# Binary convolution and layer norm block followed by FFT-based spectral filter mixing

A Trainium2 kernel in raw Bass, and a series of changes to it. Each change is traced through the code, then its result is given.

The kernel runs in phases; `norm_and_convolve` handles 16 image pairs and `mix_frequencies` 32 frequency units, each with two input slots and a `two_by_two` loop that unrolls the first and last body around a `Fori`. In `norm_and_convolve` the tensor engine centres, transposes and convolves each pair and transforms the previous pair in `step1`, while ScalarE empties all of PSUM but `p_rt`, VectorE computes statistics and reads `p_rt` and GPSIMD does elementwise products and sums. The two banks of `p_cen` serve both the centering matmuls and `step1`, and `z_saved`, which starts at 8 and gains 8 per `save_z`, guards them. In `mix_frequencies` 36 chunks per unit pass through a ring of six PSUM banks, with ScalarE copying even chunks and VectorE odd ones. All engines and DMAs are ordered by explicit semaphore counts.

## The inputs

The reference program's inputs, by name, type and shape:

~~~text
x: float32 [32, 64, 56, 56]
L0_conv_weight: float32 [64, 64, 3, 3]
L0_conv_gamma: float32 [64]
L0_conv_beta: float32 [64]
L0_conv_bn_mean: float32 [64]
L0_conv_bn_var: float32 [64]
L0_ffn_sigma: float32 [16]
L0_ffn_phi: float32 [2048, 16]
L0_ffn_M_u: float32 [4, 3, 64, 64]
L0_ffn_M_phi_plus: float32 [4, 16, 64, 64]
L0_ffn_M_phi_minus: float32 [4, 16, 64, 64]
L0_ffn_log_weights: float32 [4]
L0_ffn_gumbel: float32 [4]
~~~

## The kernel

This version passes the check below. Parts that the changes do not touch are left out, as marked.

~~~python
from contextlib import ExitStack
import numpy as np
import concourse.bass as bass
from concourse import mybir
F32 = mybir.dt.float32
BF16 = mybir.dt.bfloat16
I32 = mybir.dt.int32
ALU = mybir.AluOpType
ACT = mybir.ActivationFunctionType
AX = mybir.AxisListType.X
NIMG, CH, HGT, WID = 32, 64, 56, 56
TOK = HGT * WID
NBR = 4
KF, KU = 16, 3
PHI_LEN = 2048
NFFT = 4096
NA = 32
NB = TOK // NA
NSLOT = 64
NALPHA = 32
NROW = 2 * NSLOT
NUNIT = NSLOT // 2
NF = 2 * NALPHA
NK = 2 * KF + KU
KI = 64
KROWS = KI + NK
NPAIR = NIMG // 2
ZCOLS = NIMG * CH + NK
CROWS = 8
NCONV = HGT // CROWS
CW = CROWS * WID
ACH = 4
NTOK = NA // ACH
TW = ACH * 2 * CH
MASKG = 8
NMASK = NA // MASKG
RSQRT_MAGIC = 0x5F3759DF
NEWTON = 3
def slot_frequencies(s):
    if s:
        return [s + 128 * al for al in range(NALPHA)]
    return [128 * al for al in range(16)] + [64 + 128 * al for al in range(16)]
# ... lines 43 to 101 left out
def rsqrt_steps(nc, link, y, v, t0, t1):
    link(nc.vector.tensor_scalar(t0.bitcast(I32), v.bitcast(I32), 1, None, ALU.logical_shift_right))
    link(nc.vector.tensor_scalar(y.bitcast(I32), t0.bitcast(I32), -1.0, float(RSQRT_MAGIC), ALU.mult, ALU.add))
    for _ in range(NEWTON):
        link(nc.vector.tensor_tensor(t0, y, y, ALU.mult))
        link(nc.vector.scalar_tensor_tensor(t1, t0, -0.5, v, ALU.mult, ALU.mult))
        link(nc.vector.scalar_tensor_tensor(y, t1, 1.5, y, ALU.add, ALU.mult))
RSQRT_STEPS = 2 + 3 * NEWTON
def two_by_two(eng, count, body):
    body(0, 0, 1)
    with eng.Fori(0, (count - 2) // 2) as h:
        body(2 * h + 1, 1, h + 1)
        body(2 * h + 2, 0, h + 2)
    body(count - 1, (count - 1) % 2, (count - 1) // 2 + 1)
def after_wait(eng, sem):
    eng.sem_inc(sem, 1)
def is_first(n):
    return isinstance(n, int) and n == 0
def prepare(nc, ctx, d, keep):
    with ExitStack() as own:
        def sb(name, shape, dt=F32):
            return own.enter_context(nc.sbuf_tensor(name, shape, dt))
        def sem(name):
            return own.enter_context(nc.semaphore(name))
# ... lines 126 to 142 left out
        p_w = own.enter_context(nc.psum_tensor("p_w", [128, 4, 512], F32))
        p_f = own.enter_context(nc.psum_tensor("p_f", [128, 4, 512], F32))
# ... lines 145 to 152 left out
        def _(sp):
            for h in range(2):
                half = slice(CH * h, CH * h + CH)
                sp.dma_start(w_raw[half, :], d["weight"].rearrange("o i h w -> o (i h w)")).then_inc(loaded["conv"], 16)
                for n, name in enumerate(("gamma", "beta", "bn_mean", "bn_var")):
                    sp.dma_start(bn[half, n:n + 1], d[name].rearrange("(o a) -> o a", a=1)).then_inc(loaded["bn"], 16)
            sp.dma_start(keep["ident"][:], d["c_ident"]).then_inc(loaded["const"], 16)
            sp.dma_start(keep["center"][:], d["c_center"]).then_inc(loaded["const"], 16)
            sp.dma_start(phi[:], d["phi"].rearrange("(b a) k -> b a k", a=NA)).then_inc(loaded["phi"], 16)
            sp.dma_start(sig[:, 0, :], d["sigma"].partition_broadcast(KI)).then_inc(loaded["phi"], 16)
            sp.dma_start(sgn_a[:], d["c_sign_a"]).then_inc(loaded["phi"], 16)
            sp.dma_start(mix[:, 0:4], d["log_weights"].partition_broadcast(128)).then_inc(loaded["mix"], 16)
            sp.dma_start(mix[:, 4:8], d["gumbel"].partition_broadcast(128)).then_inc(loaded["mix"], 16)
            sp.dma_start(s1[:], d["c_step1"]).then_inc(loaded["mask"], 16)
            sp.dma_start(s2[:], d["c_step_last"]).then_inc(loaded["mask"], 16)
            sp.dma_start(mask_col[:], d["c_mask_col"]).then_inc(loaded["mask"], 16)
            sp.dma_start(mask_row[:].rearrange("p g i b -> p (g i b)"), d["c_mask_row"]).then_inc(loaded["mask"], 16)
            sp.wait_ge(m_zeroed, 1)
            for i in range(NBR):
                if i >= 2:
                    sp.wait_ge(m_used, i - 1)
                for at in (0, KI):
                    for row, n, src in ((0, KF, d["M_plus"]), (KF, KF, d["M_minus"]), (2 * KF, KU, d["M_u"])):
                        sp.dma_start(m_raw[at + row:at + row + n, i % 2, :],
                                     src[i].rearrange("k d e -> k (d e)")).then_inc(m_loaded[i % 2], 16)
            sp.wait_ge(filt_saved, 4)
            sp.dma_start(d["z"][:, :, NIMG * CH:ZCOLS], filt_z[:]).then_inc(filt_stored, 16)
            sp.wait_ge(filt_stored, 16)
        @block.gpsimd
        def _(pool):
            nc.gpsimd.memset(m_raw[:], 0.0).then_inc(m_zeroed, 1)
            nc.gpsimd.memset(sig[:, 1, :], 0.25).then_inc(zeroed, 1)
            pool.wait_ge(zeroed, 1)
            pool.wait_ge(loaded["phi"], 48)
            nc.gpsimd.tensor_tensor(sig[:, 2, :], sig[:, 0, :], sig[:, 1, :], ALU.pow).then_inc(pow_done, 1)
            nc.gpsimd.memset(keep["mt"][:], 0.0).then_inc(m_zeroed, 1)
            nc.gpsimd.memset(keep["pad"][:], 0.0).then_inc(m_zeroed, 1)
            nc.gpsimd.memset(keep["vmov"][:], 0.0).then_inc(m_zeroed, 1)
        @block.scalar
        def _(act):
            act.wait_ge(loaded["conv"], 32)
            act.wait_ge(step, 1)
            for h in range(2):
                half = slice(CH * h, CH * h + CH)
                nc.scalar.activation(w_diag[half, :, half], w_raw[half, :].rearrange("o (i t) -> o t i", t=9),
                                     ACT.Sign).then_inc(signed, 1)
            act.wait_ge(exp_in, 1)
            nc.scalar.activation(mix[:, 12:16], mix[:, 12:16], ACT.Exp).then_inc(exp_done, 1)
        @block.tensor
        def _(pe):
            pe.wait_ge(loaded["const"], 32)
            pe.wait_ge(signed, 2)
            for t in range(9):
                mm = nc.tensor.transpose(p_w[:, t // 4, 128 * (t % 4):128 * (t % 4) + 128], w_diag[:, t, :],
                                         keep["ident"][:])
            mm.then_inc(turned, 1)
            pe.wait_ge(filt_ready, 1)
            for c in range(4):
                nc.tensor.matmul(p_f[:, c, 0:8 * NK], s1[0:KI, :], filt[:, 8 * c:8 * c + 8, :],
                                 start=True, stop=True).then_inc(filt_dft, 1)
        @block.vector
        def _(dve):
            n = [0]
            def link(ins):
                n[0] += 1
                ins.then_inc(step, 1)
                dve.wait_ge(step, n[0])
# ... lines 220 to 240 left out
            link(nc.vector.tensor_copy(keep["conv_w"][:].rearrange("p t o -> p (t o)"),
                                       p_w[:, 0:3, :].rearrange("p a b -> p (a b)")[:, 0:9 * 128]))
            dve.wait_ge(loaded["mix"], 32)
            link(nc.vector.tensor_tensor(mix[:, 8:12], mix[:, 0:4], mix[:, 4:8], ALU.add))
            link(nc.vector.tensor_reduce(mix[:, 16:17], mix[:, 8:12], AX, ALU.max))
            nc.vector.tensor_scalar(mix[:, 12:16], mix[:, 8:12], mix[:, 16:17], None, ALU.subtract).then_inc(exp_in, 1)
            dve.wait_ge(exp_done, 1)
            link(nc.vector.tensor_reduce(mix[:, 17:18], mix[:, 12:16], AX, ALU.add))
# ... lines 249 to 293 left out
def norm_and_convolve(nc, d, keep):
    with ExitStack() as own:
        def sb(name, shape, dt=F32):
            return own.enter_context(nc.sbuf_tensor(name, shape, dt))
        def sem(name):
            return own.enter_context(nc.semaphore(name))
# ... lines 300 to 310 left out
        p_cen = own.enter_context(nc.psum_tensor("p_cen", [128, 2, 512], F32))
        p_conv = own.enter_context(nc.psum_tensor("p_conv", [128, 2, 512], F32))
        p_xt = own.enter_context(nc.psum_tensor("p_xt", [128, 2, 512], F32))
        p_rt = own.enter_context(nc.psum_tensor("p_rt", [128, 2, 512], F32))
        x_loaded = [sem(f"x_loaded{i}") for i in range(2)]
        (cen_ready, conv_ready, xt_ready, rt_ready, z_ready, sign_done, xt_copied, xt_squared, z_saved, y_saved,
         r_done, sq2_done, u_done, ssq1_done, x1_done, u_centered, rstd2_done, x1_stored, z_stored, step) = (
            sem(n) for n in (
                "cen_ready", "conv_ready", "xt_ready", "rt_ready", "z_ready", "sign_done", "xt_copied", "xt_squared",
                "z_saved", "y_saved", "r_done", "sq2_done", "u_done", "ssq1_done", "x1_done", "u_centered",
                "rstd2_done", "x1_stored", "z_stored", "norm_step"))
        sp_turn = sem("sp_turn")
        x_pairs = d["x"].rearrange("(q i) c h w -> q (i c) (h w)", i=2)
        block = own.enter_context(nc.Block())
        @block.sync
        def _(sp):
            def load(q, slot):
                sp.dma_start(x_in[slot][:], x_pairs[q]).then_inc(x_loaded[slot], 16)
            def store_z(q):
                sp.wait_ge(z_saved, NTOK * q + 2 * NTOK)
                after_wait(sp, sp_turn)
                sp.dma_start(d["z"][:, :, bass.ds(q * 128, 128)],
                             z_sb[:].rearrange("p c (a n) -> p (c a) n", n=128)).then_inc(z_stored, 16)
            def body(q, slot, use):
                if not is_first(q):
                    sp.wait_ge(xt_ready, NTOK * q)
                    after_wait(sp, sp_turn)
                    sp.wait_ge(r_done, NCONV * q)
                    after_wait(sp, sp_turn)
                if not (isinstance(q, int) and q == NPAIR - 1):
                    load(q + 1, 1 - slot)
                if not is_first(q):
                    store_z(q - 1)
                sp.wait_ge(x1_done, NTOK * q + NTOK)
                after_wait(sp, sp_turn)
                sp.dma_start(d["x1"][q], x1_t[:].rearrange("p c n -> p (c n)")).then_inc(x1_stored, 16)
            load(0, 0)
            two_by_two(sp, NPAIR, body)
            store_z(NPAIR - 1)
            sp.wait_ge(x1_stored, 16 * NPAIR)
            sp.wait_ge(z_stored, 16 * NPAIR)
        @block.tensor
        def _(pe):
            def step1(q):
                for c in range(NTOK):
                    if c == 0:
                        pe.wait_ge(sign_done, NCONV * q + 2 * NCONV)
                    elif c >= 2:
                        pe.wait_ge(z_saved, NTOK * q + NTOK + c - 1)
                    if c % 2 == 0:
                        pe.wait_ge(u_done, 4 * q + c // 2 + 1)
                    nc.tensor.matmul(p_cen[:, c % 2, :], keep["step1"][:, c // 2, :], u_t[:, c, :],
                                     start=True, stop=True).then_inc(z_ready, 1)
            def body(q, slot, use):
                x = x_in[slot]
                pe.wait_ge(x_loaded[slot], 16 * use)
                for c in range(NCONV):
                    if c < 2:
                        if not is_first(q) and c == 0:
                            pe.wait_ge(z_saved, NTOK * q)
                    else:
                        pe.wait_ge(sign_done, NCONV * q + c - 1)
                    nc.tensor.matmul(p_cen[:, c % 2, 0:CW], keep["center"][:], x[:, CW * c:CW * c + CW],
                                     start=True, stop=True).then_inc(cen_ready, 1)
                for c in range(NTOK):
                    if not (is_first(q) and c < 2):
                        pe.wait_ge(xt_copied, NTOK * q + c - 1)
                        pe.wait_ge(xt_squared, NTOK * q + c - 1)
                    for j in range(ACH):
                        a = ACH * c + j
                        mm = nc.tensor.matmul(p_xt[0:NB, c % 2, 128 * j:128 * j + 128], x[:, a:TOK:NA],
                                              keep["center"][:], start=True, stop=True)
                    mm.then_inc(xt_ready, 1)
                for c in range(NCONV):
                    pe.wait_ge(sign_done, NCONV * q + min(c + 2, NCONV))
                    if not (is_first(q) and c < 2):
                        pe.wait_ge(y_saved, NCONV * q + c - 1)
                    for t in range(9):
                        rows = slice(CROWS * c + t // 3, CROWS * c + t // 3 + CROWS)
                        mm = nc.tensor.matmul(p_conv[:, c % 2, 0:CW], keep["conv_w"][:, t, :],
                                              pad[:, rows, t % 3:t % 3 + WID], start=(t == 0), stop=(t == 8))
                    mm.then_inc(conv_ready, 1)
                if not is_first(q):
                    step1(q - 1)
                pe.wait_ge(r_done, NCONV * q + NCONV)
                for c in range(NTOK):
                    if not (is_first(q) and c < 2):
                        pe.wait_ge(x1_done, NTOK * q + c - 1)
                    for j in range(ACH):
                        a = ACH * c + j
                        mm = nc.tensor.transpose(p_rt[0:NB, c % 2, 128 * j:128 * j + 128], conv_y[:, a:TOK:NA],
                                                 keep["ident"][:])
                    mm.then_inc(rt_ready, 1)
            two_by_two(pe, NPAIR, body)
            for c in range(NTOK):
                q = NPAIR - 1
                pe.wait_ge(z_saved, NTOK * q + NTOK + max(c - 1, 0))
                if c % 2 == 0:
                    pe.wait_ge(u_done, 4 * q + c // 2 + 1)
                nc.tensor.matmul(p_cen[:, c % 2, :], keep["step1"][:, c // 2, :], u_t[:, c, :],
                                 start=True, stop=True).then_inc(z_ready, 1)
        @block.scalar
        def _(act):
            def save_z(q):
                if not is_first(q):
                    act.wait_ge(z_stored, 16 * q)
                for c in range(NTOK):
                    act.wait_ge(z_ready, NTOK * q + c + 1)
                    nc.scalar.activation(z_sb[:, c, :], p_cen[:, c % 2, :], ACT.Copy).then_inc(z_saved, 1)
            def body(q, slot, use):
                if not is_first(q):
                    act.wait_ge(conv_ready, NCONV * q)
                for c in range(NCONV):
                    act.wait_ge(cen_ready, NCONV * q + c + 1)
                    nc.scalar.activation(pad[:, 1 + CROWS * c:1 + CROWS * c + CROWS, 1:1 + WID],
                                         p_cen[:, c % 2, 0:CW].rearrange("p (h w) -> p h w", w=WID),
                                         ACT.Sign).then_inc(sign_done, 1)
                if not is_first(q):
                    act.wait_ge(x1_done, NTOK * q)
                for c in range(NTOK):
                    act.wait_ge(xt_ready, NTOK * q + c + 1)
                    nc.scalar.activation(xc_t[:, c, :], p_xt[0:NB, c % 2, :], ACT.Copy).then_inc(xt_copied, 1)
                    if not (is_first(q) and c < 2):
                        act.wait_ge(ssq1_done, NTOK * q + c - 1)
                    nc.scalar.activation(sq1[:, c % 2, :], p_xt[0:NB, c % 2, :], ACT.Square).then_inc(xt_squared, 1)
                if not is_first(q):
                    act.wait_ge(rt_ready, NTOK * q)
                for c in range(NCONV):
                    act.wait_ge(conv_ready, NCONV * q + c + 1)
                    nc.scalar.activation(conv_y[:, CW * c:CW * c + CW], p_conv[:, c % 2, 0:CW], ACT.Identity,
                                         bias=keep["bn"][:, 1:2], scale=keep["bn"][:, 0:1]).then_inc(y_saved, 1)
                if not is_first(q):
                    save_z(q - 1)
            act.sem_inc(z_saved, NTOK)
            two_by_two(act, NPAIR, body)
            save_z(NPAIR - 1)
        @block.gpsimd
        def _(pool):
            def normed(q):
                for c in range(4):
                    pool.wait_ge(rstd2_done, q + 1)
                    v = u_t[:, 2 * c:2 * c + 2, :].rearrange("p c (g n) -> p (c g) n", n=CH)
                    r = st2[:, 3, 16 * c:16 * c + 16].unsqueeze(2).to_broadcast([NB, 16, CH])
                    nc.gpsimd.tensor_tensor(v, v, r, ALU.mult).then_inc(u_done, 1)
            def body(q, slot, use):
                if not is_first(q):
                    normed(q - 1)
                for c in range(NCONV):
                    pool.wait_ge(y_saved, NCONV * q + c + 1)
                    v = conv_y[:, CW * c:CW * c + CW]
                    nc.gpsimd.tensor_tensor(v, v, x_in[slot][:, CW * c:CW * c + CW], ALU.add).then_inc(r_done, 1)
                for h in range(2):
                    pool.wait_ge(u_centered, 2 * q + h + 1)
                    v = u_t[:, 4 * h:4 * h + 4, :]
                    nc.gpsimd.tensor_tensor(sq2[:, 4 * h:4 * h + 4, :], v, v, ALU.mult).then_inc(sq2_done, 1)
            two_by_two(pool, NPAIR, body)
            normed(NPAIR - 1)
        @block.vector
        def _(dve):
            STEPS2 = 2 + 1 + RSQRT_STEPS
            STEPS1 = 1 + RSQRT_STEPS + 2 + 2 + 1
            STEPS = STEPS1 + STEPS2 - 1
            def rstd2(q, link):
                for h in range(2):
                    dve.wait_ge(sq2_done, 2 * q + h + 1)
                    link(nc.vector.tensor_reduce(st2[:, 1, 32 * h:32 * h + 32],
                                                 sq2[:, 4 * h:4 * h + 4, :].rearrange("p c (g n) -> p (c g) n", n=CH),
                                                 AX, ALU.add))
                link(nc.vector.tensor_scalar(st2[:, 2, :], st2[:, 1, :], 1.0 / CH, 1e-5, ALU.mult, ALU.add))
                if not is_first(q):
                    dve.wait_ge(u_done, 4 * q)
                rsqrt_steps(nc, link, st2[:, 3, :], st2[:, 2, :], st2[:, 4, :], st2[:, 5, :])
            def body(q, slot, use):
                first = is_first(q)
                base = 0 if first else STEPS1 + (q - 1) * (STEPS1 + 3 + RSQRT_STEPS)
                n = [0]
                def link(ins):
                    n[0] += 1
                    ins.then_inc(step, 1)
                    dve.wait_ge(step, base + n[0])
                for c in range(NTOK):
                    dve.wait_ge(xt_squared, NTOK * q + c + 1)
                    nc.vector.tensor_reduce(st1[:, 0, 8 * c:8 * c + 8],
                                            sq1[:, c % 2, :].rearrange("p (g n) -> p g n", n=CH),
                                            AX, ALU.add).then_inc(ssq1_done, 1)
                dve.wait_ge(ssq1_done, NTOK * q + NTOK)
                link(nc.vector.tensor_scalar(st1[:, 1, :], st1[:, 0, :], 1.0 / CH, 1e-6, ALU.mult, ALU.add))
                rsqrt_steps(nc, link, st1[:, 2, :], st1[:, 1, :], st1[:, 3, :], st1[:, 4, :])
                if not first:
                    rstd2(q - 1, link)
                    nc.vector.tensor_copy(st2[:, 4, 0:1], st2[:, 3, 0:1]).then_inc(rstd2_done, 1)
                dve.wait_ge(xt_copied, NTOK * q + NTOK)
                for h in range(2):
                    v = xc_t[:, 4 * h:4 * h + 4, :].rearrange("p c (g n) -> p (c g) n", n=CH)
                    link(nc.vector.tensor_tensor(v, v, st1[:, 2, 32 * h:32 * h + 32].unsqueeze(2)
                                                 .to_broadcast([NB, 32, CH]), ALU.mult))
                if not first:
                    dve.wait_ge(x1_stored, 16 * q)
                for c in range(NTOK):
                    dve.wait_ge(rt_ready, NTOK * q + c + 1)
                    nc.vector.tensor_tensor(x1_t[:, c, :], xc_t[:, c, :], p_rt[0:NB, c % 2, :],
                                            ALU.add).then_inc(x1_done, 1)
                for h in range(2):
                    dve.wait_ge(x1_done, NTOK * q + 4 * h + 4)
                    link(nc.vector.tensor_reduce(st2[:, 0, 32 * h:32 * h + 32],
                                                 x1_t[:, 4 * h:4 * h + 4, :].rearrange("p c (g n) -> p (c g) n", n=CH),
                                                 AX, ALU.add))
                link(nc.vector.tensor_scalar(st2[:, 0, :], st2[:, 0, :], 1.0 / CH, None, ALU.mult))
                if not first:
                    dve.wait_ge(z_ready, NTOK * q)
                for h in range(2):
                    shape = "p c (g n) -> p (c g) n"
                    nc.vector.tensor_tensor(
                        u_t[:, 4 * h:4 * h + 4, :].rearrange(shape, n=CH),
                        x1_t[:, 4 * h:4 * h + 4, :].rearrange(shape, n=CH),
                        st2[:, 0, 32 * h:32 * h + 32].unsqueeze(2).to_broadcast([NB, 32, CH]),
                        ALU.subtract).then_inc(u_centered, 1)
                assert n[0] == STEPS1 - 0 + (0 if first else 3 + RSQRT_STEPS), n[0]
            STEPS1 = 1 + RSQRT_STEPS + 2 + 3
            two_by_two(dve, NPAIR, body)
            n = [STEPS1 + (NPAIR - 1) * (STEPS1 + 3 + RSQRT_STEPS)]
            def link(ins):
                n[0] += 1
                ins.then_inc(step, 1)
                dve.wait_ge(step, n[0])
            rstd2(NPAIR - 1, link)
            nc.vector.tensor_copy(st2[:, 4, 0:1], st2[:, 3, 0:1]).then_inc(rstd2_done, 1)
PLAN = [("x", 4), ("h", 4), ("t1", 4), ("h", 4), ("t2", 4), ("h", 8), ("inv", 4), ("mix", 4)]
TAIL = ("t1", "t2", "inv")
RING = 6
def unit_chunks():
    seen, out = {}, []
    for stage, count in PLAN:
        for _ in range(count):
            k = seen.get(stage, 0)
            seen[stage] = k + 1
            out.append((stage, k, len(out)))
    return out
def chunk_is_there(stage, u):
    return (u > 0) if stage in TAIL else (u < NUNIT)
def chunks_until(u, p, engine=None):
    plan = unit_chunks()
    if isinstance(u, int):
        return sum(1 for w in range(u + 1) for stage, _, at in plan
                   if chunk_is_there(stage, w) and (w < u or at <= p) and engine in (None, at % 2))
    per_unit = sum(1 for _, _, at in plan if engine in (None, at % 2))
    missing = sum(1 for stage, _, at in plan if stage in TAIL and engine in (None, at % 2))
    return per_unit * u - missing + sum(1 for _, _, at in plan if at <= p and engine in (None, at % 2))
def mix_frequencies(nc, d, keep):
    chunks = unit_chunks()
    NCH = len(chunks)
    assert NCH % RING == 0 and NCH % 2 == 0 and RING % 2 == 0
    pos = {(s, k): p for s, k, p in chunks}
    with ExitStack() as own:
        def sb(name, shape, dt=F32):
            return own.enter_context(nc.sbuf_tensor(name, shape, dt))
        def sem(name):
            return own.enter_context(nc.semaphore(name))
        z_in = [sb(f"z_in{i}", [128, ZCOLS]) for i in range(2)]
        fwd = [sb(f"fwd{i}", [128, 3, 128]) for i in range(2)]
        inv = [sb(f"inv{i}", [128, 4, 128]) for i in range(2)]
        xf = sb("xf", [128, NF, NIMG])
        hf = sb("hf", [128, NF, 2, CH])
        y1 = sb("y1", [128, 16, 128])
        y2 = sb("y2", [128, 16, 2, NF])
        yt = sb("yt", [128, 2, 16, CH])
        wf = sb("wf", [128, 2, 16, CH])
        vmov = keep["vmov"]
        ring = own.enter_context(nc.psum_tensor("ring", [128, RING, 512], F32))
        p_v = own.enter_context(nc.psum_tensor("p_v", [128, 512], F32))
        z_loaded = [sem(f"z_loaded{i}") for i in range(2)]
        inv_loaded = [sem(f"inv_loaded{i}") for i in range(2)]
        chunk_ready, v_ready, v_saved, w_stored, w_free = (
            sem(n) for n in ("chunk_ready", "v_ready", "v_saved", "w_stored", "w_free"))
        sp_turn, pool_turn = sem("sp_turn"), sem("pool_turn")
        saved = [sem("saved_by_act"), sem("saved_by_dve")]
        z_units = d["z"].rearrange("(u r) a c -> u (r a) c", r=4)
        w_units = d["w"].rearrange("(u s r) a (h m) e -> u s h a r (m e)", s=2, r=2, h=2)
        block = own.enter_context(nc.Block())
        def out_of(stage, k, u_prev):
            def view(bank):
                if stage == "x":
                    return (xf[:, :, 8 * k:8 * k + 8].rearrange("p f i -> p i f"),
                            bank.rearrange("p (i f) -> p i f", f=NF))
                if stage == "h":
                    return (hf[:, :, :, 4 * k:4 * k + 4].rearrange("p f r e -> p e r f"),
                            bank.rearrange("p (e r f) -> p e r f", r=2, f=NF))
                if stage == "mix":
                    return y1[:, 4 * k:4 * k + 4, :].rearrange("p f n -> p (f n)"), bank
                if stage == "t1":
                    return (y2[:, :, :, 16 * k:16 * k + 16].rearrange("p m h f -> p f h m"),
                            bank.rearrange("p (f h m) -> p f h m", h=2, m=16))
                if stage == "t2":
                    return (yt[:, :, 4 * k:4 * k + 4, :].rearrange("p r m e -> p m r e"),
                            bank.rearrange("p (m r e) -> p m r e", r=2, e=CH))
                r, g = divmod(k, 2)
                return wf[:, r, 8 * g:8 * g + 8, :].rearrange("p m e -> p (m e)"), bank
            return view
        @block.sync
        def _(sp):
            def load(u, slot):
                sp.dma_start(z_in[slot][:], z_units[u]).then_inc(z_loaded[slot], 16)
                sp.dma_start(fwd[slot][:].rearrange("p n f -> p (n f)"), d["c_fwd"][u]).then_inc(z_loaded[slot], 16)
            def load_inv(u, slot):
                sp.dma_start(inv[slot][:].rearrange("p n f -> p (n f)"), d["c_inv"][u]).then_inc(inv_loaded[slot], 16)
            def body(u, slot, use):
                if not (isinstance(u, int) and u == NUNIT - 1):
                    if not is_first(u):
                        sp.wait_ge(chunk_ready, chunks_until(u - 1, pos["mix", 3]))
                        after_wait(sp, sp_turn)
                    load(u + 1, 1 - slot)
                    if not is_first(u):
                        sp.wait_ge(chunk_ready, chunks_until(u, pos["inv", 3]))
                        after_wait(sp, sp_turn)
                    load_inv(u + 1, 1 - slot)
            load(0, 0)
            load_inv(0, 0)
            two_by_two(sp, NUNIT, body)
        @block.gpsimd
        def _(pool):
            def store(u):
                for e in range(2):
                    pool.wait_ge(saved[e], chunks_until(u + 1, pos["inv", 3], e))
                after_wait(pool, pool_turn)
                for h in range(2):
                    for s in range(2):
                        rows = slice(64 * h + 32 * s, 64 * h + 32 * s + 32)
                        nc.gpsimd.dma_start(w_units[u, s, h], wf[rows].rearrange("p r m e -> p r (m e)")).then_inc(w_stored, 16)
                pool.wait_ge(w_stored, 64 * (u + 1))
                pool.sem_inc(w_free, 1)
            pool.sem_inc(w_free, 1)
            store(0)
            with pool.Fori(1, NUNIT - 1) as u:
                store(u)
            store(NUNIT - 1)
        def bank_free(eng, u, p):
            if not isinstance(u, int):
                eng.wait_ge(saved[p % 2], chunks_until(u, p, p % 2) - RING // 2)
                return
            before = [(w, at) for w in range(u + 1) for stage, _, at in chunks
                      if chunk_is_there(stage, w) and at % RING == p % RING and (w < u or at < p)]
            if before:
                eng.wait_ge(saved[p % 2], chunks_until(*before[-1], p % 2))
        def all_saved(eng, u, p):
            for e in range(2):
                eng.wait_ge(saved[e], chunks_until(u, p, e))
        @block.tensor
        def _(pe):
            def unit(u, slot, use, head, tail):
                if head:
                    pe.wait_ge(z_loaded[slot], 32 * use)
                    if not is_first(u):
                        pe.wait_ge(v_saved, u)
                    lhs = z_in[slot][:, NIMG * CH:ZCOLS]
                    nc.tensor.matmul(p_v[0:NK, 0:128], lhs, fwd[slot][:, 1, :], start=True, stop=True)
                    nc.tensor.matmul(p_v[KI:KROWS, 0:128], lhs, fwd[slot][:, 2, :], start=True,
                                     stop=True).then_inc(v_ready, 1)
                for stage, k, p in chunks:
                    if not (tail if stage in TAIL else head):
                        continue
                    bank_free(pe, u, p)
                    bank = ring[:, p % RING, :]
                    if stage == "x":
                        for i in range(8):
                            z = z_in[slot][:, CH * (8 * k + i):CH * (8 * k + i) + CH]
                            for r in range(2):
                                mm = nc.tensor.matmul(bank[CH * r:CH * r + CH, NF * i:NF * i + NF], z,
                                                      fwd[slot][:, 0, NF * r:NF * r + NF], start=True, stop=True)
                    elif stage == "h":
                        if k == 0:
                            pe.wait_ge(v_saved, u + 1)
                        for i in range(4):
                            mm = nc.tensor.matmul(bank[:, 128 * i:128 * i + 128], keep["mt"][:, 4 * k + i, :],
                                                  vmov[:], start=True, stop=True)
                    elif stage == "mix":
                        if k == 0:
                            all_saved(pe, u, pos["h", 15])
                        for i in range(4):
                            for j in range(4):
                                f = 16 * k + 4 * i + j
                                mm = nc.tensor.matmul(bank[32 * j:32 * j + 32, 128 * i:128 * i + 128], xf[:, f, :],
                                                      hf[:, f, :, :].rearrange("p r e -> p (r e)"),
                                                      start=True, stop=True, tile_position=(0, 32 * j))
                    elif stage == "t1":
                        if k == 0:
                            all_saved(pe, u - 1, pos["mix", 3])
                        for i in range(4):
                            mm = nc.tensor.transpose(bank[:, 128 * i:128 * i + 128], y1[:, 4 * k + i, :], keep["ident"][:])
                    elif stage == "t2":
                        if k == 0:
                            all_saved(pe, u, pos["t1", 3])
                        for i in range(4):
                            mm = nc.tensor.transpose(bank[:, 128 * i:128 * i + 128],
                                                     y2[:, 4 * k + i, :, :].rearrange("p h f -> p (h f)"), keep["ident"][:])
                    else:
                        if k == 0:
                            all_saved(pe, u, pos["t2", 3])
                            pe.wait_ge(inv_loaded[1 - slot], 16 * (use if slot else use - 1))
                        r_out, g = divmod(k, 2)
                        for r in range(2):
                            mm = nc.tensor.matmul(bank, inv[1 - slot][:, 2 * r + r_out, :],
                                                  yt[:, r, 8 * g:8 * g + 8, :].rearrange("p m e -> p (m e)"),
                                                  start=(r == 0), stop=(r == 1))
                    mm.then_inc(chunk_ready, 1)
            def body(u, slot, use):
                unit(u, slot, use, True, not is_first(u))
            two_by_two(pe, NUNIT, body)
            unit(NUNIT, 0, NUNIT // 2 + 1, False, True)
        def saver(eng, which, copy):
            def unit(u, head, tail):
                if head and which:
                    eng.wait_ge(v_ready, u + 1)
                    copy(vmov[0:NK, :], p_v[0:NK, 0:128])
                    copy(vmov[KI:KROWS, :], p_v[KI:KROWS, 0:128]).then_inc(v_saved, 1)
                for stage, k, p in chunks:
                    if p % 2 != which or not (tail if stage in TAIL else head):
                        continue
                    eng.wait_ge(chunk_ready, chunks_until(u, p))
                    if stage == "inv" and k < 2:
                        eng.wait_ge(w_free, u)
                    dst, src = out_of(stage, k, u)(ring[:, p % RING, :])
                    copy(dst, src).then_inc(saved[which], 1)
            two_by_two(eng, NUNIT, lambda u, slot, use: unit(u, True, not is_first(u)))
            unit(NUNIT, False, True)
        @block.scalar
        def _(act):
            saver(act, 0, lambda dst, src: nc.scalar.activation(dst, src, ACT.Copy))
        @block.vector
        def _(dve):
            saver(dve, 1, lambda dst, src: nc.vector.tensor_copy(dst, src))
def finish(nc, d, keep):
    with ExitStack() as own:
        def sb(name, shape, dt=F32):
            return own.enter_context(nc.sbuf_tensor(name, shape, dt))
        def sem(name):
            return own.enter_context(nc.semaphore(name))
# ... lines 747 to 749 left out
        p_out = own.enter_context(nc.psum_tensor("p_out", [128, 8, 512], F32))
        w_loaded = [sem(f"w_loaded{i}") for i in range(2)]
        out_stored = [sem(f"out_stored{i}") for i in range(2)]
        out_ready = sem("out_ready")
        sp_turn, pool_turn = sem("sp_turn"), sem("pool_turn")
        saved = [sem("out_by_act"), sem("out_by_dve")]
        w_rows = d["w"].rearrange("r a i e -> r a (i e)")
        out_pairs = d["out"].rearrange("(q i) c h w -> q (i c) (h w)", i=2)
        block = own.enter_context(nc.Block())
        @block.sync
        def _(sp):
            def load(q, slot):
                sp.dma_start(w_in[slot][:], w_rows[:, :, bass.ds(q * 128, 128)]).then_inc(w_loaded[slot], 16)
                sp.dma_start(x1_in[slot][:].rearrange("p a n -> p (a n)"), d["x1"][q]).then_inc(w_loaded[slot], 16)
            def body(q, slot, use):
                if not (isinstance(q, int) and q == NPAIR - 1):
                    if not is_first(q):
                        sp.wait_ge(out_ready, NTOK * q)
                        after_wait(sp, sp_turn)
                    load(q + 1, 1 - slot)
            load(0, 0)
            two_by_two(sp, NPAIR, body)
        @block.gpsimd
        def _(pool):
            def body(q, slot, use):
                for e in range(2):
                    pool.wait_ge(saved[e], 4 * q + 4)
                after_wait(pool, pool_turn)
                nc.gpsimd.dma_start(out_pairs[q], out_sb[slot][:].rearrange("p b a -> p (b a)")).then_inc(out_stored[slot], 16)
            two_by_two(pool, NPAIR, body)
            for s in range(2):
                pool.wait_ge(out_stored[s], 16 * (NPAIR // 2))
        @block.tensor
        def _(pe):
            def body(q, slot, use):
                pe.wait_ge(w_loaded[slot], 32 * use)
                for c in range(NTOK):
                    if not is_first(q):
                        pe.wait_ge(saved[c % 2], 4 * q - 4 + c // 2 + 1)
                    for j in range(ACH):
                        a = ACH * c + j
                        to = p_out[:, c, NB * j:NB * j + NB]
                        nc.tensor.matmul(to, w_in[slot][:, a, :], keep["last"][:, a // MASKG, :], start=True, stop=False)
                        mm = nc.tensor.matmul(to, x1_in[slot][:, a, :], keep["ident"][0:NB, 0:NB], start=False, stop=True)
                    mm.then_inc(out_ready, 1)
            two_by_two(pe, NPAIR, body)
        def saver(eng, which, copy):
            def body(q, slot, use):
                if not (isinstance(q, int) and q < 2):
                    eng.wait_ge(out_stored[slot], 16 * (use - 1))
                for c in range(which, NTOK, 2):
                    eng.wait_ge(out_ready, NTOK * q + c + 1)
                    copy(out_sb[slot][:, :, ACH * c:ACH * c + ACH].rearrange("p b a -> p a b"),
                         p_out[:, c, 0:ACH * NB].rearrange("p (a b) -> p a b", b=NB)).then_inc(saved[which], 1)
            body(0, 0, 1)
            body(1, 1, 1)
# ... lines 806 to 808 left out
        @block.scalar
        def _(act):
            saver(act, 0, lambda dst, src: nc.scalar.activation(dst, src, ACT.Copy))
        @block.vector
        def _(dve):
            saver(dve, 1, lambda dst, src: nc.vector.tensor_copy(dst, src))
def build(nc, d):
    d["z"] = nc.dram_tensor("z_scratch", [NROW, NA, ZCOLS], F32).ap()
    d["w"] = nc.dram_tensor("w_scratch", [NROW, NA, NIMG, CH], F32).ap()
    d["x1"] = nc.dram_tensor("x1_scratch", [NPAIR, NB, NA * 128], F32).ap()
    with ExitStack() as ctx:
        def sb(name, shape, dt=F32):
            return ctx.enter_context(nc.sbuf_tensor(name, shape, dt))
# ... lines 822 to 836 left out
_INS = {
# ... lines 838 to 842 left out
def kernel(**inputs):
# ... lines 844 to 848 left out
    for name, a in {**given, **constants()}.items():
        arrays["in_" + name] = a
        d[name] = nc.dram_tensor("in_" + name, a.shape, mybir.dt.from_np(a.dtype), kind="ExternalInput").ap()
    d["out"] = nc.dram_tensor("out_dram", given["x"].shape, F32, kind="ExternalOutput").ap()
# ... lines 853 to 856 left out
~~~

## The check

Each version is built for the chip and then run in the instruction-level simulator with its race detector on. The run must end, and the outputs must be finite and agree with the reference within bounds. A version can fail by a data race (a PSUM bank conflict among them), a semaphore race, a deadlock, NaN or inf, wrong values, a read of memory that it has not written, or a refusal by the build. The simulator fills memory that was never written with NaN and refuses most reads of bytes that still belong to an earlier tile.

## Change 1, to the kernel above

~~~diff
--- before.py
+++ after.py
@@ -404,7 +404,10 @@
             two_by_two(pe, NPAIR, body)
             for c in range(NTOK):
                 q = NPAIR - 1
-                pe.wait_ge(z_saved, NTOK * q + NTOK + max(c - 1, 0))
+                if c < 2:
+                    pe.wait_ge(z_saved, NTOK * q)
+                else:
+                    pe.wait_ge(z_saved, NTOK * q + c - 1)
                 if c % 2 == 0:
                     pe.wait_ge(u_done, 4 * q + c // 2 + 1)
                 nc.tensor.matmul(p_cen[:, c % 2, :], keep["step1"][:, c // 2, :], u_t[:, c, :],
~~~

In the closing loop of the tensor block of norm_and_convolve, the matmuls of the last pair now wait for z_saved values lower by NTOK. Two things are to be checked: whether for c >= 2 the Copy of chunk c - 2 has left its p_cen bank, and whether for c < 2 save_z(NPAIR - 2) has emptied both banks.

`act.sem_inc(z_saved, NTOK)` puts 8 into `z_saved` and every `save_z` adds 8. Hence 120 stands for save_z(0) to save_z(13), save_z(14) takes the count from 120 to 128, and save_z(15) takes it from 128 to 136. For c >= 2 the new line asks for 120 + c - 1, which is 121 to 126, and Copies of save_z(14) supply those counts. The Copy of chunk c - 2 of save_z(15) is not waited for.

For c < 2 the line asks for 120. The highest count the tensor engine has seen before is in step1(14), run inside body(15): at c == 7 it waits for 8 * 14 + 8 + 6 = 126, the Copies of chunks 0 to 5. Chunk 6 sits in bank 0 and chunk 7 in bank 1. The later waits on `r_done`, `x1_done` and `u_done` come from work that needs neither of these two Copies of save_z(14).

So the c == 0 matmul can write `p_cen` bank 0 while ScalarE still reads chunk 6 there. It precedes c == 2 in the loop, so this fault is met first.

Verdict: it fails with a data race.

Result: the version failed with a data race.

~~~text
PsumBankConflict: PSUM bank conflict (core 0): PE WRITE(p_cen) and the earlier Activation READ(p_cen) both use PSUM bank 0, partitions 0-31, and nothing orders them: the earlier instruction is Activation instruction #602 and engine PE is only synchronized with Activation instructions through #601. Two engines may not access one 2048-byte PSUM bank within the same 32-partition quadrant at the same time, reads included and whether or not their bytes overlap (here partitions 0-127 on Activation and 0-127 on PE): the bank is one single-ported RAM per partition and the hardware does not arbitrate. On trn2 the NEFF runs to completion and NRT reports TRAINIUM_NC_ERROR_TYPE_PSUM_COLLISION (NRT_EXEC_COMPLETED_WITH_ERR, code 1004), a colliding read can return corrupted data and a colliding Activation or DVE write is mostly dropped; measured for every pairing of a PE write, an Activation read or write and a DVE read or write in one block, clean across quadrants and across banks. Order the two with a semaphore wait, or put them on different banks. (neuron-cc's scheduler fences such pairs, in a pass concourse does not run; Tile serializes the accesses to each PSUM bank.)
[cut]
~~~

## Change 2, to the kernel above

~~~diff
--- before.py
+++ after.py
@@ -327,7 +327,7 @@
             def load(q, slot):
                 sp.dma_start(x_in[slot][:], x_pairs[q]).then_inc(x_loaded[slot], 16)
             def store_z(q):
-                sp.wait_ge(z_saved, NTOK * q + 2 * NTOK)
+                sp.wait_ge(z_saved, NTOK * q + NTOK)
                 after_wait(sp, sp_turn)
                 sp.dma_start(d["z"][:, :, bass.ds(q * 128, 128)],
                              z_sb[:].rearrange("p c (a n) -> p (c a) n", n=128)).then_inc(z_stored, 16)
@@ -356,7 +356,7 @@
                     if c == 0:
                         pe.wait_ge(sign_done, NCONV * q + 2 * NCONV)
                     elif c >= 2:
-                        pe.wait_ge(z_saved, NTOK * q + NTOK + c - 1)
+                        pe.wait_ge(z_saved, NTOK * q + c - 1)
                     if c % 2 == 0:
                         pe.wait_ge(u_done, 4 * q + c // 2 + 1)
                     nc.tensor.matmul(p_cen[:, c % 2, :], keep["step1"][:, c // 2, :], u_t[:, c, :],
@@ -366,8 +366,9 @@
                 pe.wait_ge(x_loaded[slot], 16 * use)
                 for c in range(NCONV):
                     if c < 2:
-                        if not is_first(q) and c == 0:
-                            pe.wait_ge(z_saved, NTOK * q)
+                        if not is_first(q) and not (isinstance(q, int) and q == 1):
+                            if c == 0:
+                                pe.wait_ge(z_saved, NTOK * q - NTOK)
                     else:
                         pe.wait_ge(sign_done, NCONV * q + c - 1)
                     nc.tensor.matmul(p_cen[:, c % 2, 0:CW], keep["center"][:], x[:, CW * c:CW * c + CW],
@@ -404,7 +405,10 @@
             two_by_two(pe, NPAIR, body)
             for c in range(NTOK):
                 q = NPAIR - 1
-                pe.wait_ge(z_saved, NTOK * q + NTOK + max(c - 1, 0))
+                if c < 2:
+                    pe.wait_ge(z_saved, NTOK * q)
+                else:
+                    pe.wait_ge(z_saved, NTOK * q + c - 1)
                 if c % 2 == 0:
                     pe.wait_ge(u_done, 4 * q + c // 2 + 1)
                 nc.tensor.matmul(p_cen[:, c % 2, :], keep["step1"][:, c // 2, :], u_t[:, c, :],
@@ -441,7 +445,6 @@
                                          bias=keep["bn"][:, 1:2], scale=keep["bn"][:, 0:1]).then_inc(y_saved, 1)
                 if not is_first(q):
                     save_z(q - 1)
-            act.sem_inc(z_saved, NTOK)
             two_by_two(act, NPAIR, body)
             save_z(NPAIR - 1)
         @block.gpsimd
@@ -580,8 +583,7 @@
         p_v = own.enter_context(nc.psum_tensor("p_v", [128, 512], F32))
         z_loaded = [sem(f"z_loaded{i}") for i in range(2)]
         inv_loaded = [sem(f"inv_loaded{i}") for i in range(2)]
-        chunk_ready, v_ready, v_saved, w_stored, w_free = (
-            sem(n) for n in ("chunk_ready", "v_ready", "v_saved", "w_stored", "w_free"))
+        chunk_ready, v_ready, v_saved, w_stored = (sem(n) for n in ("chunk_ready", "v_ready", "v_saved", "w_stored"))
         sp_turn, pool_turn = sem("sp_turn"), sem("pool_turn")
         saved = [sem("saved_by_act"), sem("saved_by_dve")]
         z_units = d["z"].rearrange("(u r) a c -> u (r a) c", r=4)
@@ -637,8 +639,6 @@
                         rows = slice(64 * h + 32 * s, 64 * h + 32 * s + 32)
                         nc.gpsimd.dma_start(w_units[u, s, h], wf[rows].rearrange("p r m e -> p r (m e)")).then_inc(w_stored, 16)
                 pool.wait_ge(w_stored, 64 * (u + 1))
-                pool.sem_inc(w_free, 1)
-            pool.sem_inc(w_free, 1)
             store(0)
             with pool.Fori(1, NUNIT - 1) as u:
                 store(u)
@@ -726,8 +726,8 @@
                     if p % 2 != which or not (tail if stage in TAIL else head):
                         continue
                     eng.wait_ge(chunk_ready, chunks_until(u, p))
-                    if stage == "inv" and k < 2:
-                        eng.wait_ge(w_free, u)
+                    if stage == "inv" and k < 2 and not (isinstance(u, int) and u < 2):
+                        eng.wait_ge(w_stored, 64 * (u - 1))
                     dst, src = out_of(stage, k, u)(ring[:, p % RING, :])
                     copy(dst, src).then_inc(saved[which], 1)
             two_by_two(eng, NUNIT, lambda u, slot, use: unit(u, True, not is_first(u)))
~~~

The change drops the initial NTOK from z_saved and lowers its waits, and replaces w_free with waits on w_stored. Two things are to be checked: whether each lowered z_saved wait still holds a p_cen or z_sb access until the right save_z Copy is done, and whether the w_stored wait keeps inv copies off wf until the previous store has landed, including at u equal to 1.

With `act.sem_inc(z_saved, NTOK)` gone, `z_saved` starts at 0 and reaches 8 * (q + 1) after save_z(q). `store_z` asks for 8q + 8, all of save_z(q). `step1` asks for 8q + c - 1, the Copies through chunk c - 2, because the Trainium skill's PSUM page states that ScalarE is strict FIFO. The centering wait 8q - 8 covers save_z(q - 2), and the closing loop's 120 covers save_z(0) to save_z(14). At q = 1, a `Fori` value, the centering wait is 0; the only earlier `p_cen` readers are pair 0's seven Signs, and body(0) waits for `sign_done` 7 before its convolution chunk 5.

Each `store` issues four DMAs of 16, so `w_stored` gains 64 and store(0) to store(u - 2) make 64 * (u - 1). Unit u copies the data of unit u - 1 into `wf`, so that is the store that must have landed. The wait stands before chunk 28 on ScalarE and chunk 29 on VectorE, each engine's first inv copy. At u = 1 it asks for 0, and no store has yet read `wf`. Literal u = 0 has no inv chunk.

Verdict: it passes the check.

Result: the version passed the check.

## Change 3, to the kernel above

~~~diff
--- before.py
+++ after.py
@@ -517,7 +517,7 @@
                                                  AX, ALU.add))
                 link(nc.vector.tensor_scalar(st2[:, 0, :], st2[:, 0, :], 1.0 / CH, None, ALU.mult))
                 if not first:
-                    dve.wait_ge(z_ready, NTOK * q)
+                    dve.wait_ge(z_saved, NTOK * q)
                 for h in range(2):
                     shape = "p c (g n) -> p (c g) n"
                     nc.vector.tensor_tensor(
~~~

Before the vector block subtracts the mean into u_t, it now waits for z_saved instead of z_ready, at the same value NTOK * q. Two things are to be checked: whether every matmul of step1(q - 1) has finished reading u_t before the subtract writes it, and whether z_saved can reach that value without ACT depending on this subtract.

`z_saved` starts at 8, so the value 8q means that save_z(0) to save_z(q - 2) are done; it says nothing of step1(q - 1). Another wait does. In the tensor block's body(q), `step1(q - 1)` precedes the transposes that increment `rt_ready`. VectorE waits for `rt_ready` from 8q + 1 to 8q + 8 before its `x1_t` adds, which precede the subtract. The Trainium skill's page on TensorE states that matmuls complete in program order, so all eight `u_t` reads of step1(q - 1) are over by then. Those matmuls also waited for `u_done` up to 4q, so `normed(q - 1)` has finished with `u_t`, and VectorE has waited for `sq2_done` 2q itself.

The count 8q is completed by save_z(q - 2), which ScalarE runs in its body(q - 1). Its `z_ready` comes from step1(q - 2) in the tensor engine's body(q - 1), which needs `normed(q - 2)` and hence `rstd2_done` from VectorE's body(q - 1). Its `z_stored` comes from store_z(q - 3). None of these needs the subtract of body(q). At q = 1 the initial 8 meets the wait.

Verdict: it passes the check.

Result: the version passed the check.

## Change 4, on top of change 2

~~~diff
--- before.py
+++ after.py
@@ -549,16 +549,6 @@
             seen[stage] = k + 1
             out.append((stage, k, len(out)))
     return out
-def chunk_is_there(stage, u):
-    return (u > 0) if stage in TAIL else (u < NUNIT)
-def chunks_until(u, p, engine=None):
-    plan = unit_chunks()
-    if isinstance(u, int):
-        return sum(1 for w in range(u + 1) for stage, _, at in plan
-                   if chunk_is_there(stage, w) and (w < u or at <= p) and engine in (None, at % 2))
-    per_unit = sum(1 for _, _, at in plan if engine in (None, at % 2))
-    missing = sum(1 for stage, _, at in plan if stage in TAIL and engine in (None, at % 2))
-    return per_unit * u - missing + sum(1 for _, _, at in plan if at <= p and engine in (None, at % 2))
 def mix_frequencies(nc, d, keep):
     chunks = unit_chunks()
     NCH = len(chunks)
@@ -589,6 +579,8 @@
         z_units = d["z"].rearrange("(u r) a c -> u (r a) c", r=4)
         w_units = d["w"].rearrange("(u s r) a (h m) e -> u s h a r (m e)", s=2, r=2, h=2)
         block = own.enter_context(nc.Block())
+        def ready_at(u, p):
+            return NCH * u + p + 1
         def out_of(stage, k, u_prev):
             def view(bank):
                 if stage == "x":
@@ -618,11 +610,11 @@
             def body(u, slot, use):
                 if not (isinstance(u, int) and u == NUNIT - 1):
                     if not is_first(u):
-                        sp.wait_ge(chunk_ready, chunks_until(u - 1, pos["mix", 3]))
+                        sp.wait_ge(chunk_ready, ready_at(u - 1, pos["x", 3]))
                         after_wait(sp, sp_turn)
                     load(u + 1, 1 - slot)
                     if not is_first(u):
-                        sp.wait_ge(chunk_ready, chunks_until(u, pos["inv", 3]))
+                        sp.wait_ge(chunk_ready, ready_at(u, pos["inv", 3]))
                         after_wait(sp, sp_turn)
                     load_inv(u + 1, 1 - slot)
             load(0, 0)
@@ -632,7 +624,7 @@
         def _(pool):
             def store(u):
                 for e in range(2):
-                    pool.wait_ge(saved[e], chunks_until(u + 1, pos["inv", 3], e))
+                    pool.wait_ge(saved[e], (NCH // 2) * (u + 1) + pos["inv", 3] // 2 + (1 if e <= pos["inv", 3] % 2 else 0))
                 after_wait(pool, pool_turn)
                 for h in range(2):
                     for s in range(2):
@@ -644,16 +636,12 @@
                 store(u)
             store(NUNIT - 1)
         def bank_free(eng, u, p):
-            if not isinstance(u, int):
-                eng.wait_ge(saved[p % 2], chunks_until(u, p, p % 2) - RING // 2)
+            if is_first(u) and p < RING:
                 return
-            before = [(w, at) for w in range(u + 1) for stage, _, at in chunks
-                      if chunk_is_there(stage, w) and at % RING == p % RING and (w < u or at < p)]
-            if before:
-                eng.wait_ge(saved[p % 2], chunks_until(*before[-1], p % 2))
+            eng.wait_ge(saved[p % 2], (NCH // 2) * u + p // 2 - RING // 2 + 1)
         def all_saved(eng, u, p):
             for e in range(2):
-                eng.wait_ge(saved[e], chunks_until(u, p, e))
+                eng.wait_ge(saved[e], (NCH // 2) * u + (p - e) // 2 + 1)
         @block.tensor
         def _(pe):
             def unit(u, slot, use, head, tail):
@@ -667,6 +655,8 @@
                                      stop=True).then_inc(v_ready, 1)
                 for stage, k, p in chunks:
                     if not (tail if stage in TAIL else head):
+                        pe.wait_ge(chunk_ready, ready_at(u, p) - 1) if ready_at(u, p) > 1 else None
+                        pe.sem_inc(chunk_ready, 1)
                         continue
                     bank_free(pe, u, p)
                     bank = ring[:, p % RING, :]
@@ -723,9 +713,12 @@
                     copy(vmov[0:NK, :], p_v[0:NK, 0:128])
                     copy(vmov[KI:KROWS, :], p_v[KI:KROWS, 0:128]).then_inc(v_saved, 1)
                 for stage, k, p in chunks:
-                    if p % 2 != which or not (tail if stage in TAIL else head):
+                    if p % 2 != which:
                         continue
-                    eng.wait_ge(chunk_ready, chunks_until(u, p))
+                    eng.wait_ge(chunk_ready, ready_at(u, p))
+                    if not (tail if stage in TAIL else head):
+                        eng.sem_inc(saved[which], 1)
+                        continue
                     if stage == "inv" and k < 2 and not (isinstance(u, int) and u < 2):
                         eng.wait_ge(w_stored, 64 * (u - 1))
                     dst, src = out_of(stage, k, u)(ring[:, p % RING, :])
~~~

The change counts every chunk of every unit, incrementing chunk_ready and saved with sem_inc for skipped chunks, and lets load(u + 1) start after chunk x 3 of unit u - 1. Two things are to be checked: whether saved[which] reaches a count only after all copies it stands for have completed, and whether nothing reads z_in[1 - slot] or fwd[1 - slot] after that x chunk.

In unit 0, ScalarE copies chunks 0, 2, 4 and 6, then meets the skipped t1 chunks 8 and 10. There it waits for `chunk_ready` 9 and 11 and runs `eng.sem_inc(saved[which], 1)`. Those waits concern matmuls, not its own Copies. The Trainium skill's PSUM page states that a semaphore op runs on the sequencer, which waits only for earlier instructions to be dispatched.

The tensor engine passes its own skipped chunks 8 to 11 and reaches chunk 12, where `bank_free` asks `saved[0]` for 0 + 6 - 3 + 1 = 4. Four is meant to be the Copies of chunks 0, 2, 4 and 6. Copies 0 and 2 plus the two sequencer increments also make 4, with Copy 6 still reading ring bank 0, which chunk 12 writes. Unit 32's skipped chunks repeat the fault, but only after unit 0.

For the earlier load, `z_in` and `fwd` of unit u - 1 are read by the two `p_v` matmuls and x chunks 0 to 3 only. Position 3 is the last reader, so that place holds; `saved[0]` is ambiguous at chunk 12.

Verdict: it fails with a semaphore race.

Result: the version failed with a semaphore race.

~~~text
SemaphoreRace: PE (I-2780) waits for semaphore $154 saved_by_act >= 4, which can be met by Activation (I-3986) (incremented it to 2), Activation (I-3988) (incremented it to 3), Activation (I-3990) (incremented it to 4) and also by Activation (I-3986) (incremented it to 2), Activation (I-3992) (incremented it to 5), Activation (I-3994) (incremented it to 6): on hardware the wait may pass after either.
~~~
